# A change to a kernel

A Trainium2 kernel in raw Bass. Each change is traced through the code before it is run; then its result is given, and at the end why.

## The inputs

From the reference program:

~~~python
kernel_name = 'mk_gnn_ffn_d2_gnn_r8_13be2c'
~~~

The reference program's inputs, by name, type and shape:

~~~text
x: float32 [2500, 1024]
src: int32 [40000]
dst: int32 [40000]
edge_weight: float32 [40000]
L0_gnn_W: float32 [1024, 1024]
L0_ffn_ln1_g: float32 [1024]
L0_ffn_ln1_b: float32 [1024]
L0_ffn_w1: float32 [512, 1024]
L0_ffn_b1: float32 [512]
L0_ffn_ln2_g: float32 [512]
L0_ffn_ln2_b: float32 [512]
L0_ffn_w2: float32 [1024, 512]
L0_ffn_b2: float32 [1024]
L1_gnn_W: float32 [4, 1024, 256]
L1_gnn_a_l: float32 [4, 256]
L1_gnn_a_r: float32 [4, 256]
L1_ffn_router_w: float32 [1024, 8]
L1_ffn_router_b: float32 [8]
L1_ffn_sw1: float32 [1024, 256]
L1_ffn_sb1: float32 [256]
L1_ffn_sw2: float32 [256, 1024]
L1_ffn_sb2: float32 [1024]
L1_ffn_rw1: float32 [8, 1024, 256]
L1_ffn_rb1: float32 [8, 256]
L1_ffn_rw2: float32 [8, 256, 1024]
L1_ffn_rb2: float32 [8, 1024]
~~~

## The kernel

This version passes the check below. Parts that the changes do not touch are left out, as marked.

~~~python
from contextlib import ExitStack
import concourse.bass as bass
from concourse import mybir
F32 = mybir.dt.float32
F32R = mybir.dt.float32r
BF16 = mybir.dt.bfloat16
I32 = mybir.dt.int32
U32 = mybir.dt.uint32
ALU = mybir.AluOpType
ACT = mybir.ActivationFunctionType
AX = mybir.AxisListType
P = 128
N_NODES = 2500
N_EDGES = 40000
D = 1024
KD = D // P
HALF = 512
EPS = 1e-5
NT = -(-N_NODES // P)
LAST = N_NODES - (NT - 1) * P
NPAD = NT * P
EP, EC = 125, 320
GT = 2
NG = (N_EDGES + NT * (GT * P - 1)) // (GT * P)
NE = NG * GT
# ... lines 26 to 28 left out
HEADS = 4
# ... lines 30 to 33 left out
NATIVE = 3
AHEAD = 4
EXPERTS = 8
EH = 256
TOPK = 2
NPAIR = NT * TOPK
PG = (N_NODES * TOPK + EXPERTS * (GT * P - 1)) // (GT * P)
PG += PG % 2
PT = PG * GT
# ... lines 43 to 47 left out
SPLIT_BEFORE = {max(0, at - 7): b for b, at in enumerate(BATCH_AT)}
TURN_BEFORE = {max(0, at - 5): b for b, at in enumerate(BATCH_AT)}
COPY_BEFORE = {max(0, at - 4): b for b, at in enumerate(BATCH_AT)}
# ... lines 51 to 59 left out
RING = 6
# ... lines 61 to 65 left out
    __getattr__ = dict.__getitem__
class Steps:
    def __init__(self, eng, sem):
        self.eng, self.sem, self.n = eng, sem, 0
    def done(self, ins):
        ins.then_inc(self.sem, 1)
        self.n = self.n + 1
    def link(self, ins):
        self.done(ins)
        self.eng.wait_ge(self.sem, self.n)
def at_least(eng, sem, value):
    if not isinstance(value, int) or value > 0:
        eng.wait_ge(sem, value)
class Item:
    def __init__(self, j, unroll, off):
        self.j, self.unroll, self.off = j, unroll, off
        self.i = j * unroll + off
    def buf(self, count):
# ... lines 84 to 90 stand in the diff
        def item(lag):
            if (first and b < lag) or (last and b >= lag):
                return None
            return Item(j, unroll, b - lag)
        body(item, b)
    for j in range(lead):
        for b in range(unroll):
            step(j, b, j == 0, False)
# ... lines 99 to 109 stand in the diff
        step(turns, b, False, True)
class Alloc:
    def __init__(self, nc, ctx):
        self.nc, self.ctx, self.sems = nc, ctx, []
        ctx.callback(self.end)
    def end(self):
        if self.sems:
            self.nc.clear_and_free_semaphores(self.sems)
            self.nc.all_engine_barrier()
    def sb(self, name, shape, dt=F32):
        return self.ctx.enter_context(self.nc.sbuf_tensor(name, shape, dt))
    def psum(self, name, shape, dt=F32):
        return self.ctx.enter_context(self.nc.psum_tensor(name, shape, dt))
    def sem(self, name):
        self.sems.append(self.nc.alloc_semaphore(name))
        return self.sems[-1]
def split_products(pe, out, lefts, rights, chunks, start=True, stop=True):
    for k in range(chunks):
        (lh, ll), (rh, rl) = lefts(k), rights(k)
        for n, (x, y) in enumerate(((lh, rh), (lh, rl), (ll, rh))):
            mm = pe.matmul(out, x, y, start=start and k == 0 and n == 0, stop=stop and k == chunks - 1 and n == 2)
    return mm
def stage_sort_and_project(nc, g):
    with ExitStack() as ctx:
        a = Alloc(nc, ctx)
        sb, sem = a.sb, a.sem
# ... lines 136 to 146 left out
        iota_g, iota_c, iota_r = sb("iota_g", [P, NG]), sb("iota_c", [P, NE]), sb("iota_r", [P, P])
# ... lines 148 to 151 left out
        ranked, of_group = sb("ranked", [P, 2, EC], I32), sb("of_group", [P, NG])
# ... lines 153 to 170 left out
        turned, z = a.psum("z0_turned", [P, 2, HALF]), a.psum("z0_z", [P, 2, HALF])
        counts, placed = a.psum("edge_counts", [P, HALF]), a.psum("placed", [P, 3, HALF])
# ... lines 173 to 179 left out
        (w_high, w_low, zeros_ready, lists_clear, pool_ready, iotas_ready, rows_ready, merge_used, in_row_ready, counted, v_done, x_in,
         pads_ready, abs_ready, sums_ready, quant_ready, quant_turned, quant_kept, to_row_ready, apart_ready,
         to_col_ready, placed_used) = (sem(n) for n in (
             "w_high w_low zeros_ready lists_clear pool_ready iotas_ready rows_ready merge_used in_row_ready counted v_done x_all_in "
             "x_pads_ready abs_ready sums_ready quant_ready quant_turned quant_kept to_row_ready apart_ready "
# ... lines 185 to 199 left out
        def _(sp):
            rows = lambda t: t.rearrange("(p c) -> p c", p=EP)
            sp.dma_start(dst_i[e, :], rows(g.dst)).then_inc(dst_in, 16)
            sp.dma_start(src_in[e, :], rows(g.src_in)).then_inc(edges_in, 16)
            sp.dma_start(w_in[e, :], rows(g.edge_weight)).then_inc(edges_in, 16)
# ... lines 205 to 210 left out
            def load_tile(n):
                count = LAST if n == NT - 1 else P
                at_least(sp, xn_ready, n - 1)
                sp.dma_start(x_ring[0:count, n % 2, :], g.x[n * P:n * P + count, :]).then_inc(x_ring_in[n % 2], 16)
# ... lines 215 to 249 left out
        def _(pool):
# ... lines 251 to 267 left out
            q.iota(iota_g[:], pattern=[[GT * P, NG]], base=0, channel_multiplier=0, **small).then_inc(iotas_ready, 1)
            pool.wait_ge(lists_clear, 16 * LISTS)
            pool.wait_ge(rows_ready, 1)
            for c in range(SCATTERED):
                k = c % LISTS
                at_least(pool, scattered[k], c // LISTS * 16)
                pool.indirect_dma_start(
                    out=g.lists[k], out_offset=bass.IndirectOffsetOnAxis(ap=row_i[0:EP, c:c + 1], axis=0),
                    in_=payload[0:EP, c, :], in_offset=None).then_inc(scattered[k], 16)
# ... lines 277 to 279 left out
        def _(pe):
# ... lines 281 to 297 left out
            def place_columns(columns):
                for j in columns:
                    pe.wait_ge(to_row_ready, j + 1)
                    pe.wait_ge(to_col_ready, j + 1)
                    for k, (bank, first, last) in enumerate(((0, True, True), (1, True, True), (2, True, False), (2, False, True))):
                        mm = t.matmul(placed[:, bank, 0:NE], to_row[e, j % RING, k, :], to_col[e, j % RING, :],
                                      start=j == 0 and first, stop=j == PLACED - 1 and last)
                    mm.then_inc(placed_used, 1)
# ... lines 306 to 334 left out
        def _(act):
# ... lines 336 to 338 left out
            def root(n):
                k = n % 2
                act.wait_ge(mv_ready, n + 1)
                s_.activation(std[:, k:k + 1], mv[:, k, 1:2], ACT.Sqrt, bias=g.eps[:, 0:1]).then_inc(std_ready, 1)
            for k in range(KD // 2):
                act.wait_ge(w_raw_in[k], 16)
                s_.copy(w_hi[:, 2 * k:2 * k + 2, :], w_raw[:, 2 * k:2 * k + 2, :]).then_inc(w_high, 1)
                if k == 1:
                    root(0)
            def apart(j):
                at_least(act, to_col_ready, j - 1)
                s_.activation(col_apart[e, j % 2, :], iota_c[e, :], ACT.Square, bias=minus_col[e, j:j + 1]).then_inc(apart_ready, 1)
            def to_columns(columns):
                for j in columns:
# ... lines 353 to 358 left out
                    act.wait_ge(apart_ready, j + 1)
                    at_least(act, placed_used, j - RING + 1)
                    s_.activation(to_col[e, j % RING, :], col_apart[e, j % 2, :], ACT.Relu, bias=ones_f[e, 0:1],
                                  scale=-1.0).then_inc(to_col_ready, 1)
            for s in range(SORT_STEPS):
                n = tile_of(s, 3)
                if n is not None:
                    act.wait_ge(z_ready, 2 * n + 2)
                    s_.copy(zout[:, n % 2, HALF:D], z[:, 1, :]).then_inc(z_copied, 1)
                n = tile_of(s, 1)
                if n is not None:
                    act.wait_ge(turned_ready, n + 1)
                    at_least(act, z_ready, 2 * (n - 1))
                    s_.copy(hi[:, n % 2].rearrange("p k n -> p (k n)"), turned[:].rearrange("p h n -> p (h n)")).then_inc(hi_ready, 1)
# ... lines 373 to 375 left out
                if n is not None:
# ... lines 377 to 380 left out
                    s_.activation(xn[:, k, :], x_ring[:, k, :], ACT.Identity, bias=nmr[:, k:k + 1],
                                  scale=rstd[:, k:k + 1]).then_inc(xn_ready, 1)
# ... lines 383 to 387 left out
                if n is not None:
                    act.wait_ge(z_ready, 2 * n + 1)
                    at_least(act, stored[n % 2], n // 2 * 16)
                    s_.copy(zout[:, n % 2, 0:HALF], z[:, 0, :]).then_inc(z_copied, 1)
                to_columns(columns[len(columns) // 2:])
                for m in quant_in(s):
                    act.wait_ge(quant_turned, m + 1)
                    if m < 4:
                        out = g.t1[:, :, m * P:(m + 1) * P]
                        src = turned[:].rearrange("p h (c n) -> p (h c) n", n=P)
                    else:
                        out = g.t2[:, :, (m - 4) * 2 * P:(m - 3) * 2 * P].rearrange("p c (a n) -> p a c n", a=2)
                        src = turned[:].rearrange("p a (c n) -> p a c n", n=P)
                    s_.copy(out, src).then_inc(quant_kept, 1)
        @block.vector
        def _(dve):
# ... lines 404 to 472 left out
            def to_rows(columns):
                for j in columns:
                    at_least(dve, placed_used, j - RING + 1)
                    v.scalar_tensor_tensor(out=to_row[e, j % RING], in0=iota_r[e].unsqueeze(1).to_broadcast([EP, 4, P]),
                                           scalar=at_row[e, j:j + 1],
                                           in1=held[e, j, :].unsqueeze(2).to_broadcast([EP, 4, P]),
                                           op0=ALU.is_equal, op1=ALU.mult).then_inc(to_row_ready, 1)
            def arrived(n):
                dve.wait_ge(raw_in[n % 2], 16 * (n // 2 + 1))
            def absolute_sum(m):
# ... lines 483 to 485 left out
                if m == 7:
                    dve.wait_ge(raw_used, SUMS + 8)
                    v.tensor_reduce(abs_all[:], abs_sum[:], AX.X, ALU.add).then_inc(abs_ready, 1)
# ... lines 489 to 573 left out
def gather_groups(nc, pool, r, g, table):
    for i in range(NG):
        at_least(pool, r.multiplied, i - 3)
        for q in range(GT):
            slot = i % 4 * GT + q
            pool.indirect_dma_start(
                out=r.rows[:, slot, :], out_offset=None, in_=table,
                in_offset=bass.IndirectOffsetOnAxis(ap=g.src[:, i * GT + q:i * GT + q + 1], axis=0),
            ).then_inc(r.gathered[slot], 16)
# ... lines 583 to 588 left out
            **{s: a.sem(f"g0_{s}") for s in ("multiplied", "pace")})
        share = a.sb("g0_share", [P, 4, P])
        goes = a.sb("g0_goes", [P, 4, P], F32R)
# ... lines 592 to 663 left out
def stage_first_ffn(nc, g):
    with ExitStack() as ctx:
        a = Alloc(nc, ctx)
        sb = lambda n, s, dt=F32: a.sb(f"f0_{n}", s, dt)
# ... lines 668 to 678 left out
        rows = sb("rows", [P, 2, D])
# ... lines 680 to 730 left out
        def _(pe):
# ... lines 732 to 748 left out
            for s in range(STEPS):
# ... lines 750 to 782 left out
                if n is not None:
# ... lines 784 to 792 left out
                    mm.then_inc(h2_ready, 1)
        @block.scalar
        def _(act):
            s_ = nc.scalar
            s_.copy(t1[:].rearrange("p c n -> p (c n)"), g.t1[:].rearrange("p c n -> p (c n)")).then_inc(t1_ready, 1)
# ... lines 798 to 804 left out
            for s in range(STEPS):
                if s <= 3:
                    high(s)
                for k, (first, end, at) in enumerate(FIRST_NORM):
                    if at == s:
                        act.wait_ge(mv_ready, end)
                        s_.activation(std[:, first:end], mv[:, first:end, 1], ACT.Sqrt, bias=eps_eps[:, 0:1],
                                      scale=1.0 + EPS).then_inc(std_ready, 1)
                for k, (first, end, at) in enumerate(SECOND_NORM):
                    if at == s:
                        act.wait_ge(mv2_ready, end)
                        s_.activation(std2[:, first:end], mv2[:, first:end, 1], ACT.Sqrt,
                                      bias=g.eps[:, 0:1]).then_inc(std2_ready, 1)
                n = tile_of(s, 0)
                if n is not None:
                    act.wait_ge(rstd_ready, 1 + max(k for k in range(len(FIRST_NORM)) if FIRST_NORM[k][0] <= n))
                    at_least(act, turned_ready, n - 1)
                    s_.activation(rows[:, n % 2, :], g.x_all[:, n, :], ACT.Identity, bias=nmr[:, n:n + 1],
                                  scale=rstd[:, n:n + 1]).then_inc(rows_ready, 1)
# ... lines 824 to 830 left out
                if n is not None:
# ... lines 832 to 835 left out
                    s_.activation(rows2[:, n % 2, :], hidden[:, n, :], ACT.Identity, bias=nmr2[:, n:n + 1],
                                  scale=rstd2[:, n:n + 1]).then_inc(rows2_ready, 1)
                n = tile_of(s, 2, 1)
                if n is not None:
# ... lines 840 to 843 left out
                    s_.copy(hi2[:, n % 2].rearrange("p k n -> p (k n)"), turned[:, n % 2, :]).then_inc(hi2_ready, 1)
# ... lines 845 to 933 left out
    done = Z_FIRST
# ... lines 935 to 938 left out
        done = upto
def stage_attention(nc, g):
    with ExitStack() as ctx:
        a = Alloc(nc, ctx)
        sb = lambda n, s, dt=F32: a.sb(f"t_{n}", s, dt)
# ... lines 944 to 956 left out
        apart = sb("apart", [P, 8, P], F32R)
# ... lines 958 to 964 left out
        PAIRS, SC = NT // GT, 4 * HEADS
# ... lines 966 to 985 left out
        def _(sp):
# ... lines 987 to 989 left out
            for k, (n, count) in enumerate(BLOCKS):
                sp.dma_start(g.place_rows[n:n + count, :], place_turned[0:count, k, :]).then_inc(places_stored, 16)
            sp.wait_ge(scores_done, 1)
            sp.dma_start(g.el.rearrange("(t p) h -> p t h", p=P), g.scores[:, :, 0:HEADS]).then_inc(el_stored, 16)
            for t in range(NT):
                sp.wait_ge(z_kept, 2 * t + 2)
                sp.dma_start(g.z1[t * P:(t + 1) * P, :], zout[:, t % 2, :]).then_inc(stored[t % 2], 16)
# ... lines 997 to 1000 left out
        def _(pool):
            q = nc.gpsimd
            pool.wait_ge(el_stored, 16)
            for n in range(NE):
                at_least(pool, taken, n - EL_LEAD)
                q.indirect_dma_start(
                    out=g.edge_el[:, n, :], out_offset=None, in_=g.el,
                    in_offset=bass.IndirectOffsetOnAxis(ap=g.src[:, n:n + 1], axis=0),
                ).then_inc(el_in[BATCH_OF[n]], 16)
        @block.tensor
        def _(pe):
# ... lines 1012 to 1021 left out
            def score_pair(i):
# ... lines 1023 to 1026 left out
                for c in range(KD):
                    for m, part in enumerate((pair_hi, pair_lo)):
                        mm = t.matmul(masked[0:SC, k, 0:GT * P], g.att[:, c, :], part[:, k, c, :],
                                      start=c == 0 and m == 0, stop=c == KD - 1 and m == 1)
                mm.then_inc(scores_ready, 1)
# ... lines 1032 to 1050 left out
            def z_product(j):
# ... lines 1052 to 1062 left out
                mm = t.matmul(z[:, h, :], left[:, k, c, :], right[:, c, h * HALF:(h + 1) * HALF],
                              start=c == 0 and part == 0, stop=c == KD - 1 and part == 2)
                if (j + 1) % (PRODUCTS // 2) == 0:
                    mm.then_inc(z_ready, 1)
                if j % PRODUCTS == PRODUCTS // 2 and n + 1 < NT:
                    turn_tile(n + 1, NT + n + 1)
            def turn_rows(b):
                pe.wait_ge(parts_ready, b + 1)
# ... lines 1071 to 1075 left out
            def mask_chunk(n):
# ... lines 1077 to 1079 left out
                pe.wait_ge(apart_ready, n + 1)
                at_least(pe, taken, n - 2)
                t.matmul(masked[:, n % 3, :], apart[:, n % 8, :], never[:].rearrange("p h n -> p (h n)"),
# ... lines 1083 to 1096 left out
        def _(act):
            s = nc.scalar
            def high(n, count):
                act.wait_ge(turned_ready, count + 1)
                if count < NT:
                    at_least(act, scores_ready, n // GT - 1)
                    s.copy(pair_hi[:, n // GT % 2, :, n % GT * P:(n % GT + 1) * P],
                           bank_of(count)[:].rearrange("p h (c n) -> p (h c) n", n=P)).then_inc(hi_ready, 1)
                else:
                    at_least(act, z_ready, 2 * (n - 1))
                    s.copy(hi[:, n % 2].rearrange("p k n -> p (k n)"),
                           bank_of(count)[:].rearrange("p h n -> p (h n)")).then_inc(hi_ready, 1)
            def normed(n):
                s.activation(g.x_all[:, n, :], g.x_all[:, n, :], ACT.Identity, bias=nmr[:, n:n + 1],
                             scale=rstd[:, n:n + 1]).then_inc(xn_odd, 1)
            s.activation(std[:], g.node_mv[:, :, 1], ACT.Sqrt, bias=g.eps[:, 0:1]).then_inc(std_ready, 1)
# ... lines 1113 to 1120 left out
            for k in range(KD // 2):
# ... lines 1122 to 1124 left out
                s.copy(w_hi[:, 2 * k:2 * k + 2, :], w_raw[:, 2 * k:2 * k + 2, :]).then_inc(w_high, 1)
            def keep(j):
# ... lines 1127 to 1129 left out
                s.copy(zout[:, n % 2, h * HALF:(h + 1) * HALF], z[:, h, :]).then_inc(z_kept, 1)
            def set_apart(n):
                at_least(act, masked_ready, n - 7)
                s.activation(apart[:, n % 8, :], g.iota1[:], ACT.Square,
                             bias=minus_place[:, n:n + 1]).then_inc(apart_ready, 1)
            def rows(b):
                act.wait_ge(rows_turned, b + 1)
                at_least(act, masked_ready, BATCH_AT[b - 1] if b else 0)
                s.copy(el_rows[0:2 * BATCH, b % 2, :], row_bank[0:2 * BATCH, :]).then_inc(rows_ready, 1)
            act.wait_ge(pick_ready, 1)
            ahead = 5
            for n, products in attention_turns():
# ... lines 1142 to 1144 left out
                else:
                    if n in COPY_BEFORE:
                        rows(COPY_BEFORE[n])
# ... lines 1148 to 1155 left out
        def _(dve):
            v = nc.vector
            st = Steps(dve, v_done)
            def low(n, count):
                dve.wait_ge(hi_ready, count + 1)
                if count < NT:
                    tokens = slice(n % GT * P, (n % GT + 1) * P)
                    at_least(dve, scores_ready, n // GT - 1)
                    v.tensor_tensor(pair_lo[:, n // GT % 2, :, tokens], bank_of(count)[:].rearrange("p h (c n) -> p (h c) n", n=P),
                                    pair_hi[:, n // GT % 2, :, tokens].bitcast(F32), ALU.subtract).then_inc(lo_ready, 1)
                    return
                v.tensor_tensor(lo[:, n % 2].rearrange("p k n -> p (k n)"), bank_of(count)[:].rearrange("p h n -> p (h n)"),
# ... lines 1168 to 1182 left out
            for k, (n, count) in enumerate(BLOCKS):
                v.tensor_copy(place_turned[0:count, k, :], row_bank[0:count, k * P:(k + 1) * P]).then_inc(places_kept, 1)
# ... lines 1185 to 1213 left out
            def parts(b):
# ... lines 1215 to 1218 left out
                edges = g.edge_el[:, chunks, :]
                whole = edges.rearrange("p n h -> p h n")
                st.link(v.tensor_scalar(far[:, 0:size], g.place[:, chunks], 0.0, -FAR, ALU.is_equal, ALU.mult))
                st.link(v.tensor_tensor(edges, edges, far[:, 0:size].unsqueeze(2).to_broadcast([P, size, HEADS]), ALU.add))
                st.link(v.tensor_copy(el_parts[:, b % 2, :, 0, 0:size], whole))
                v.tensor_tensor(el_parts[:, b % 2, :, 1, 0:size], whole, el_parts[:, b % 2, :, 0, 0:size].bitcast(F32),
                                ALU.subtract).then_inc(parts_ready, 1)
            def take(n):
                dve.wait_ge(masked_ready, n + 1)
                q = n % GT
                v.tensor_reduce(largest[:, q, :], masked[:, n % 3, :].rearrange("p (h n) -> p h n", h=HEADS), AX.X,
                                ALU.max).then_inc(taken, 1)
                if q == GT - 1:
                    tile = dve.value_load(g.ntile[0:1, n // GT:n // GT + 1], min_val=0, max_val=NT - 1)
                    to = by_flat[:, bass.ds(tile * HEADS, HEADS)]
# ... lines 1234 to 1239 left out
                        parts(SPLIT_BEFORE[n])
                    take(n)
                for j in products:
                    if j % PRODUCTS == PRODUCTS // 2:
                        m = j // PRODUCTS
                        if m + 1 < NT:
                            low(m + 1, NT + m + 1)
                        dve.wait_ge(turned_ready, min(NT + m + 2, 2 * NT))
                        v.memset(g.x_all[:, m, :], 0.0)
            er, shift = g.scores[:, :, HEADS:2 * HEADS], by_node[:]
            st.link(v.tensor_tensor(shift, shift, er, ALU.add))
            v.scalar_tensor_tensor(out=g.scores[:, :, 0:HEADS], in0=shift, scalar=SLOPE, in1=shift, op0=ALU.mult,
                                   op1=ALU.max)
def stage_second_graph(nc, g):
    with ExitStack() as ctx:
        a = Alloc(nc, ctx)
        r = Named(
            rows=a.sb("g1_rows", [P, 4 * GT, D]),
# ... lines 1258 to 1286 stand in the diff
            for j in range(NG // AHEAD):
                at_least(sp, comes_ready, AHEAD * (j - 1))
                rows = g.place_rows[j * AHEAD * GT:(j + 1) * AHEAD * GT, :].rearrange("n p -> (n p)")
# ... lines 1290 to 1296 stand in the diff
            act.wait_ge(parts_ready, 1)
# ... lines 1298 to 1340 stand in the diff
            parts_of = ((0, HALF), (HALF, NATIVE * HF))
            def high(it, c):
                first, last = parts_of[c]
                t.matmul(sums[:, it.buf(2), c, 0:last - first], goes[:, it.buf(4), 1, :], scaled_hi[:, it.buf(2), first:last],
                         start=True, stop=False)
            def whole(it, h, n, q, start, stop):
# ... lines 1347 to 1353 stand in the diff
                    pe.wait_ge(scaled_ready, it.i + 1)
                    at_least(pe, added, it.i - 1)
# ... lines 1356 to 1370 stand in the diff
                    pe.wait_ge(r.gathered[k * GT + 1], (it.turn(4) + 1) * 16)
                    pe.wait_ge(r.gathered[k * GT], (it.turn(4) + 1) * 16)
                    whole(it, NATIVE, HEADS, 1, True, False)
                    whole(it, NATIVE, NATIVE, 0, False, True)
                    high(it, 1)
                    pe.wait_ge(share_v, it.i + 1)
                    for h in range(NATIVE):
                        whole(it, h, h, 0, False, False)
                    pe.wait_ge(split_ready, it.i + 1)
                    for c, (first, last) in enumerate(parts_of):
# ... lines 1381 to 1404 stand in the diff
                    to, tot = flat[:, bass.ds(tile * D, D)], totals_flat[:, bass.ds(tile * HEADS, HEADS)]
                    dve.wait_ge(r.multiplied, it.i + 1)
# ... lines 1407 to 1425 stand in the diff
                                    ALU.is_equal).then_inc(goes_ready, 1)
                if it:
# ... lines 1428 to 1456 stand in the diff
    for m in range(EH // P):
        cols = slice(m * P, (m + 1) * P)
        mm = split_products(t, out[:, m * GT * P:(m + 1) * GT * P], lambda c: (w_hi[:, c, cols], w_lo[:, c, cols]),
                            lambda c: (x_hi[:, c, :], x_lo[:, c, :]), KD)
    return mm
def expert_output(t, out, h_hi, h_lo, w_hi, w_lo, q):
    tokens = slice(q * P, (q + 1) * P)
    for h in range(2):
        cols = slice(h * HALF, (h + 1) * HALF)
        mm = split_products(t, out[:, h, :], lambda m: (h_hi[:, m, tokens], h_lo[:, m, tokens]),
                            lambda m: (w_hi[:, m, cols], w_lo[:, m, cols]), EH // P)
    return mm
def stage_shared_expert(nc, g):
    with ExitStack() as ctx:
        a = Alloc(nc, ctx)
        sb = lambda n, s, dt=F32: a.sb(f"s_{n}", s, dt)
        w1_hi, w1_lo = sb("w1_hi", [P, KD, EH], F32R), sb("w1_lo", [P, KD, EH], F32R)
        w2_hi, w2_lo = sb("w2_hi", [P, 2, D], F32R), sb("w2_lo", [P, 2, D], F32R)
# ... lines 1475 to 1477 left out
        x2, rows, kept = sb("x2", [P, 4, D]), sb("rows", [P, 2, GT, D]), sb("kept", [P, NT // GT, GT * P])
        raw_of = kept[:].rearrange("p i n -> p (i n)")[:, 0:GT * D], rows[:, 1].rearrange("p q d -> p (q d)")
# ... lines 1480 to 1485 left out
        turned, y = a.psum("s_turned", [P, 2, HALF]), a.psum("s_y", [P, GT, 2, HALF])
        hidden, logits = a.psum("s_hidden", [P, 2, GT * P]), a.psum("s_logits", [P, HALF])
# ... lines 1488 to 1499 left out
        def _(sp):
# ... lines 1501 to 1516 left out
            for s in range(STEPS):
# ... lines 1518 to 1521 left out
                if i is not None:
                    sp.wait_ge(m.rows_ready, (i + 1) * GT)
                    sp.dma_start(g.xn3[i * GT * P:(i + 1) * GT * P, :].rearrange("(q p) d -> p q d", p=P),
                                 rows[:, i % 2]).then_inc(rows_out[i % 2], 16)
# ... lines 1526 to 1544 left out
        def _(pe):
            t = nc.tensor
            def turn(i, q):
                n = i * GT + q
                pe.wait_ge(m.rows_ready, n + 1)
                at_least(pe, m.lo_ready, n)
                for c in range(KD):
                    tr = t.transpose(turned[:, c // 4, (c % 4) * P:(c % 4 + 1) * P], rows[:, i % 2, q, c * P:(c + 1) * P],
                                     g.ident[:])
                tr.then_inc(m.turned_ready, 1)
            def output(i, q):
# ... lines 1556 to 1560 left out
                for h in range(2):
                    cols = slice(h * HALF, (h + 1) * HALF)
                    mm = split_products(t, y[:, q, h, :], h_part, lambda c: (w2_hi[:, c, cols], w2_lo[:, c, cols]), 2)
                mm.then_inc(m.y_ready, 1)
            for s in range(STEPS):
# ... lines 1566 to 1572 left out
                for q in range(GT):
                    i = pair_of(s, 2)
                    if i is not None:
                        turn(i, q)
# ... lines 1577 to 1580 left out
                if i is not None:
# ... lines 1582 to 1586 left out
                    for c in range(2):
                        cols = slice(c * P, (c + 1) * P)
                        mm = split_products(t, hidden[:, c, :], lambda k: (w1_hi[:, k, cols], w1_lo[:, k, cols]),
                                       lambda k: (hi[:, k, :], lo[:, k, :]), KD)
                    mm.then_inc(m.hidden_ready, 1)
# ... lines 1592 to 1594 left out
                    for k in range(KD):
                        t.matmul(logits[parts, 0:GT * P], rw_parts[:, k, :], hi[:, k, :], start=k == 0, stop=False)
                        mm = t.matmul(logits[0:EXPERTS, 0:GT * P], rw_hi[:, k, :], lo[:, k, :], start=False, stop=k == KD - 1)
                    mm.then_inc(m.logit_ready, 1)
        @block.scalar
        def _(act):
            s_ = nc.scalar
            def high(i, q):
                act.wait_ge(m.turned_ready, i * GT + q + 1)
                at_least(act, m.logit_ready, i)
                s_.copy(hi[:, :, q * P:(q + 1) * P], turned[:].rearrange("p h (c n) -> p (h c) n", n=P)).then_inc(m.hi_ready, 1)
            def normed(i, q):
# ... lines 1607 to 1613 left out
                s_.activation(rows[:, i % 2, q, :], g.x_all[:, n, :], ACT.Identity, bias=nmr[:, n:n + 1],
                              scale=rstd[:, n:n + 1]).then_inc(m.rows_ready, 1)
            def high_parts(k):
                act.wait_ge(raw_in[k], 16)
                s_.copy((w1_hi, w2_hi)[k][:].rearrange("p a b -> p (a b)"), raw_of[k]).then_inc(m.w_high, 1)
            high_parts(0)
            for s in range(STEPS):
                for q in range(GT):
# ... lines 1622 to 1625 left out
                    if i is not None:
                        if q == 0:
                            act.wait_ge(m.mv_ready, (i + 1) * GT)
                            s_.activation(std[:, i * GT:(i + 1) * GT], mv[:, i * GT:(i + 1) * GT, 1], ACT.Sqrt,
                                          bias=g.eps[:, 0:1]).then_inc(m.std_ready, 1)
                        normed(i, q)
                if s == 1:
                    high_parts(1)
                    act.wait_ge(m.small_in, 64)
                    s_.copy(rw_hi[:], rw[:]).then_inc(m.w_high, 1)
                i = pair_of(s, 2)
                if i is not None:
                    act.wait_ge(m.hidden_ready, i + 1)
                    for c in range(2):
                        at_least(act, m.split_ready, 2 * (i - 1) + c + 1)
                        s_.activation(act_out[:, c, :], hidden[:, c, :], ACT.Gelu, bias=bias1[:, c:c + 1]).then_inc(m.act_ready, 1)
                    act.wait_ge(m.logit_ready, i + 1)
                    s_.copy(kept[parts, i, :], logits[parts, 0:GT * P]).then_inc(m.logit_kept, 1)
# ... lines 1644 to 1731 left out
def stage_route(nc, g):
    with ExitStack() as ctx:
        a = Alloc(nc, ctx)
        sb = lambda n, s, dt=F32: a.sb(f"r_{n}", s, dt)
# ... lines 1736 to 1798 left out
        def _(act):
            act.wait_ge(shifted, 1)
            nc.scalar.activation(probs[:], probs[:], ACT.Exp).then_inc(exps, 1)
            act.wait_ge(is_col_ready, 1)
            for c in range(NPAIR):
                for k in range(2):
                    nc.scalar.activation(at_pair[:, c, 1 + k, :], is_col[:, c, :], ACT.Copy,
                                         scale=prob_parts[:, k, c:c + 1].bitcast(F32)).then_inc(probs_placed, 1)
        @block.tensor
        def _(pe):
# ... lines 1809 to 1817 left out
            for n, m in enumerate(ORDER):
# ... lines 1819 to 1821 left out
                for c in range(m * STEP, (m + 1) * STEP):
                    last = n == len(ORDER) - 1 and c == (m + 1) * STEP - 1
                    if m < PAIR_STEPS:
                        mm = t.matmul(sorted_pairs[:, 0:3 * PT], at_row[:, c, :],
                                      at_pair[:, c].rearrange("p a n -> p (a n)"), start=c == 0, stop=last)
                    else:
                        mm = t.matmul(sorted_pairs[:, 0:PT], at_row[:, c, :], at_spare[:, c - NPAIR, :], start=False,
                                      stop=last)
            mm.then_inc(pairs_sorted, 1)
# ... lines 1831 to 1948 left out
        sb = lambda n, s, dt=F32: a.sb(f"e_{n}", s, dt)
# ... lines 1950 to 1953 left out
        rows = g.shared[:].rearrange("p (k q d) -> p k q d", k=2, q=GT)
# ... lines 1955 to 1964 left out
        gathered = [[a.sem(f"e_gathered{k}{q}") for q in range(GT)] for k in range(2)]
# ... lines 1966 to 2161 left out
def build(nc, x, src, dst, edge_weight, W0, ln1_g, ln1_b, w1, b1, ln2_g, ln2_b, w2, b2, W1, a_l, a_r,
# ... lines 2163 to 2165 left out
    g = Named(
# ... lines 2167 to 2171 left out
        place_rows=nc.dram_tensor("place_rows", [NE, P], BF16, kind="Internal").ap(),
# ... lines 2173 to 2179 left out
        g.src = a.sb("edge_src", [P, NE], I32)
# ... lines 2181 to 2185 left out
        g.unit, g.scale = a.sb("unit", [P, 2]), a.sb("scale", [P, 2])
# ... lines 2187 to 2195 left out
        g.edge_el = shared[:, ends[1]:ends[2]].rearrange("p (t h) -> p t h", t=NE)
# ... lines 2197 to 2235 left out
~~~

## The check

Each version is built for the chip and then run in the instruction-level simulator with its race detector on. The run must end, and the outputs must be finite and agree with the reference within bounds. A version can fail by a data race, a semaphore race, a deadlock, NaN or inf, wrong values, a read of memory that it has not written, or a refusal by the build. The simulator fills memory that was never written with NaN and refuses most reads of bytes that still belong to an earlier tile.

## Change 1, to the kernel above

~~~diff
--- before.py
+++ after.py
@@ -84,7 +84,7 @@
         return self.off % count
     def turn(self, count):
         return self.j * (self.unroll // count) + self.off // count
-def in_steps(eng, count, unroll, body, steps=None, per_step=0, lead=1):
+def in_steps(eng, count, unroll, body, steps=None, per_turn=0, lead=1):
     turns = count // unroll
     assert turns * unroll == count
     def step(j, b, first, last):
@@ -99,11 +99,11 @@
     entry = steps.n if steps else 0
     with eng.Fori(lead, turns - 1) as j:
         if steps:
-            steps.n = entry + (j - lead) * (unroll * per_step)
+            steps.n = entry + (j - lead) * per_turn
         for b in range(unroll):
             step(j, b, False, False)
     if steps:
-        steps.n = entry + (turns - 1 - lead) * unroll * per_step
+        steps.n = entry + (turns - 1 - lead) * per_turn
     for b in range(unroll):
         step(turns - 1, b, False, False)
     for b in range(unroll):
@@ -1258,29 +1258,29 @@
             gathered=[a.sem(f"g1_gathered{k}") for k in range(4 * GT)],
             **{s: a.sem(f"g1_{s}") for s in ("multiplied", "pace")})
         goes = a.sb("g1_goes", [P, 4, GT, P], F32R)
-        comes = a.sb("g1_comes", [P, 2, GT, P], F32R)
+        comes = a.sb("g1_comes", [P, 4, GT, P], F32R)
         place_of = a.sb("g1_place_of", [P, 2, AHEAD * GT * P], BF16)
-        apart = a.sb("g1_apart", [P, 2, GT * P])
-        lanes, minus_lane, one = a.sb("g1_lanes", [P, P]), a.sb("g1_minus_lane", [P, 1]), a.sb("g1_one", [P, 1])
+        lanes, lane = a.sb("g1_lanes", [P, P]), a.sb("g1_lane", [P, 1])
         parts = a.sb("g1_parts", [P, NT, 2, 2 * HEADS], F32R)
         node = a.sb("g1_node", [P, 4, 2, 2 * HEADS], F32R)
-        factor = a.sb("g1_factor", [P, 4, GT, HEADS])
-        of_node, score = a.sb("g1_of_node", [P, GT, 2 * HEADS]), a.sb("g1_score", [P, GT, HEADS])
+        factor = a.sb("g1_factor", [P, 2 * AHEAD, GT, HEADS])
+        of_node, score = a.sb("g1_of_node", [P, AHEAD * GT, 2 * HEADS]), a.sb("g1_score", [P, AHEAD * GT, HEADS])
         share = a.sb("g1_share", [P, 2, HEADS + 1, P])
         scaled_hi, scaled_lo = a.sb("g1_scaled_hi", [P, 2, D], F32R), a.sb("g1_scaled_lo", [P, 2, D], F32R)
         of_edge_bank = a.psum("g1_of_edge", [P, HALF])
-        of_edge = of_edge_bank[:, 0:GT * 4 * HEADS].rearrange("p (q n) -> p q n", q=GT)
+        of_edge = of_edge_bank[:, 0:2 * AHEAD * GT * 4 * HEADS].rearrange("p (k q n) -> p k q n", k=2 * AHEAD, q=GT)
         place_in = [a.sem(f"g1_place_in{k}") for k in range(2)]
         sums, totals = a.psum("g1_sums", [P, 2, 2, HALF]), a.psum("g1_totals", [P, 2, HALF])
-        (parts_ready, goes_ready, apart_ready, comes_ready, node_ready, of_edge_ready, score_ready, factor_ready,
+        (lane_ready, parts_ready, goes_ready, comes_ready, node_ready, of_edge_ready, score_ready, factor_ready,
          share_v, share_a, scaled_ready, split_ready, added, v_done) = (
             a.sem(f"g1_{n}") for n in (
-                "parts_ready", "goes_ready", "apart_ready", "comes_ready", "node_ready", "of_edge_ready",
+                "lane_ready", "parts_ready", "goes_ready", "comes_ready", "node_ready", "of_edge_ready",
                 "score_ready", "factor_ready", "share_v", "share_a", "scaled_ready",
                 "split_ready", "added", "v_done"))
         flat = g.x_all[:].rearrange("p t d -> p (t d)")
         totals_flat = g.sums[:].rearrange("p t h -> p (t h)")
         parts_flat = parts[:].rearrange("p t a h -> p (t a h)")
+        SCORED, SCALED, SUMMED, KEPT = AHEAD + 1, AHEAD + 2, AHEAD + 3, AHEAD + 4
         block = ctx.enter_context(nc.Block())
         @block.sync
         def _(sp):
@@ -1290,7 +1290,34 @@
                 sp.dma_start(place_of[:, j % 2, :], rows.partition_broadcast(P)).then_inc(place_in[j % 2], 16)
         @block.gpsimd
         def _(pool):
-            gather_groups(nc, pool, r, g, g.z1)
+            q = nc.gpsimd
+            def gather(i):
+                at_least(pool, r.multiplied, i - 3)
+                for c in range(GT):
+                    slot = i % 4 * GT + c
+                    q.indirect_dma_start(
+                        out=r.rows[:, slot, :], out_offset=None, in_=g.z1,
+                        in_offset=bass.IndirectOffsetOnAxis(ap=g.src[:, i * GT + c:i * GT + c + 1], axis=0),
+                    ).then_inc(r.gathered[slot], 16)
+            def come(i):
+                if i >= NG:
+                    return
+                if i % AHEAD == 0:
+                    pool.wait_ge(place_in[i // AHEAD % 2], (i // AHEAD // 2 + 1) * 16)
+                at_least(pool, of_edge_ready, i - 3)
+                at = i % AHEAD * GT * P
+                q.tensor_scalar(comes[:, i % 4].rearrange("p q n -> p (q n)"),
+                                place_of[:, i // AHEAD % 2, at:at + GT * P], lane[:, 0:1], None,
+                                ALU.is_equal).then_inc(comes_ready, 1)
+            for i in range(NG):
+                gather(i)
+                if i == 0:
+                    pool.wait_ge(lane_ready, 1)
+                if i < AHEAD:
+                    come(2 * i)
+                    come(2 * i + 1)
+                else:
+                    come(i + AHEAD)
         @block.scalar
         def _(act):
             s = nc.scalar
@@ -1298,43 +1325,35 @@
             def body(item, b):
                 it = item(0)
                 if it:
-                    k, m, at = it.buf(4), it.buf(2), it.off % AHEAD * GT * P
-                    act.wait_ge(place_in[it.off // AHEAD], (it.j + 1) * 16)
-                    s.activation(apart[:, m, :], place_of[:, it.off // AHEAD, at:at + GT * P], ACT.Square,
-                                 bias=minus_lane[:, 0:1]).then_inc(apart_ready, 1)
                     at_least(act, of_edge_ready, it.i - 3)
                     act.sem_inc(r.pace, 1)
                     tile = act.value_load(g.ntile[0:1, bass.ds(it.i, 1)], min_val=0, max_val=NT - 1)
-                    s.copy(node[:, k].rearrange("p a h -> p (a h)"),
+                    s.copy(node[:, it.buf(4)].rearrange("p a h -> p (a h)"),
                            parts_flat[:, bass.ds(tile * 4 * HEADS, 4 * HEADS)]).then_inc(node_ready, 1)
-                    act.wait_ge(apart_ready, it.i + 1)
-                    at_least(act, of_edge_ready, it.i - 1)
-                    s.activation(comes[:, m].rearrange("p q n -> p (q n)"), apart[:, m, :], ACT.Relu, bias=one[:, 0:1],
-                                 scale=-1.0).then_inc(comes_ready, 1)
-                it = item(2)
+                it = item(SCALED)
                 if it:
-                    k, m = it.buf(4), it.buf(2)
+                    k, m, f = it.buf(4), it.buf(2), it.buf(2 * AHEAD)
                     act.wait_ge(r.gathered[k * GT + 1], (it.turn(4) + 1) * 16)
-                    act.wait_ge(factor_ready, it.i + 1)
+                    act.wait_ge(factor_ready, it.turn(AHEAD) + 1)
                     act.wait_ge(goes_ready, it.i + 1)
                     at_least(act, r.multiplied, it.i - 1)
                     for h in range(NATIVE):
                         cols = slice(h * HF, (h + 1) * HF)
                         ins = s.activation(scaled_hi[:, m, cols], r.rows[:, k * GT + 1, cols], ACT.Copy,
-                                           scale=factor[:, k, 1, h:h + 1])
+                                           scale=factor[:, f, 1, h:h + 1])
                     ins.then_inc(scaled_ready, 1)
-                    for n, q, h in ((2, 0, 2), (3, 0, 3), (4, 1, NATIVE)):
+                    for n, q, h in ((1, 0, 1), (2, 0, 2), (3, 0, 3), (4, 1, NATIVE)):
                         ins = s.activation(share[:, m, n, :], goes[:, k, q, :].bitcast(F32), ACT.Copy,
-                                           scale=factor[:, k, q, h:h + 1])
+                                           scale=factor[:, f, q, h:h + 1])
                     ins.then_inc(share_a, 1)
-                it = item(1)
-                if it:
-                    k = it.buf(4)
-                    act.wait_ge(score_ready, it.i + 1)
-                    at_least(act, r.multiplied, it.i - 3)
-                    s.activation(factor[:, k].rearrange("p q h -> p (q h)"), score[:].rearrange("p q h -> p (q h)"),
-                                 ACT.Exp).then_inc(factor_ready, 1)
-            in_steps(act, NG, 2 * AHEAD, body, lead=1)
+                it = item(SCORED)
+                if it and it.off % AHEAD == 0:
+                    f = it.buf(2 * AHEAD)
+                    act.wait_ge(score_ready, it.turn(AHEAD) + 1)
+                    at_least(act, r.multiplied, it.i - AHEAD)
+                    s.activation(factor[:, f:f + AHEAD].rearrange("p k q h -> p (k q h)"),
+                                 score[:].rearrange("p q h -> p (q h)"), ACT.Exp).then_inc(factor_ready, 1)
+            in_steps(act, NG, 2 * AHEAD, body, lead=2)
         @block.tensor
         def _(pe):
             t = nc.tensor
@@ -1347,7 +1366,7 @@
                 t.matmul(sums[:, it.buf(2), h // 2, h % 2 * HF:(h % 2 + 1) * HF], share[:, it.buf(2), n, :],
                          r.rows[:, it.buf(4) * GT + q, h * HF:(h + 1) * HF], start=start, stop=stop)
             def body(item, b):
-                it = item(3)
+                it = item(SUMMED)
                 if it:
                     k, m = it.buf(4), it.buf(2)
                     pe.wait_ge(goes_ready, it.i + 1)
@@ -1356,15 +1375,15 @@
                     high(it, 0)
                 it = item(1)
                 if it:
-                    m = it.buf(2)
                     pe.wait_ge(comes_ready, it.i + 1)
                     pe.wait_ge(node_ready, it.i + 1)
-                    at_least(pe, score_ready, it.i)
+                    if it.off % AHEAD == 0:
+                        at_least(pe, score_ready, it.turn(AHEAD) - 1)
                     for q in range(GT):
-                        mm = t.matmul(of_edge[:, q, :], comes[:, m, q, :], node[:, it.buf(4)].rearrange("p a h -> p (a h)"),
-                                      start=True, stop=True)
+                        mm = t.matmul(of_edge[:, it.buf(2 * AHEAD), q, :], comes[:, it.buf(4), q, :],
+                                      node[:, it.buf(4)].rearrange("p a h -> p (a h)"), start=True, stop=True)
                     mm.then_inc(of_edge_ready, 1)
-                it = item(3)
+                it = item(SUMMED)
                 if it:
                     k, m = it.buf(4), it.buf(2)
                     pe.wait_ge(share_a, it.i + 1)
@@ -1381,24 +1400,22 @@
                         t.matmul(sums[:, m, c, 0:last - first], goes[:, k, 1, :], scaled_lo[:, m, first:last],
                                  start=False, stop=True)
                     for q in range(GT):
-                        mm = t.matmul(totals[:, m, 0:HEADS], goes[:, k, q, :].bitcast(F32), factor[:, k, q, :],
-                                      start=q == 0, stop=q == GT - 1)
+                        mm = t.matmul(totals[:, m, 0:HEADS], goes[:, k, q, :].bitcast(F32),
+                                      factor[:, it.buf(2 * AHEAD), q, :], start=q == 0, stop=q == GT - 1)
                     mm.then_inc(r.multiplied, 1)
-            in_steps(pe, NG, 4, body, lead=2)
+            in_steps(pe, NG, 2 * AHEAD, body, lead=2)
         @block.vector
         def _(dve):
             v = nc.vector
             st = Steps(dve, v_done)
             st.link(v.tensor_tensor(lanes[:], g.ident[:], g.iota1[:], ALU.mult))
-            st.link(v.tensor_reduce(minus_lane[:], lanes[:], AX.X, ALU.add))
-            st.done(v.tensor_scalar(minus_lane[:], minus_lane[:], -1.0, None, ALU.mult))
-            st.done(v.memset(one[:], 1.0))
+            v.tensor_reduce(lane[:], lanes[:], AX.X, ALU.add).then_inc(lane_ready, 1)
             st.link(v.tensor_copy(parts[:, :, 0, :], g.scores[:]))
             v.tensor_tensor(parts[:, :, 1, :], g.scores[:], parts[:, :, 0, :].bitcast(F32),
                             ALU.subtract).then_inc(parts_ready, 1)
             flat_score = score[:].rearrange("p q h -> p (q h)")
             def body(item, b):
-                it = item(4)
+                it = item(KEPT)
                 if it:
                     m = it.buf(2)
                     tile = dve.value_load(g.ntile[0:1, bass.ds(it.i, 1)], min_val=0, max_val=NT - 1)
@@ -1407,19 +1424,22 @@
                     at_least(dve, added, it.i)
                     v.tensor_tensor(tot, tot, totals[:, m, 0:HEADS], ALU.add)
                     v.tensor_tensor(to, to, sums[:, m].rearrange("p h n -> p (h n)"), ALU.add).then_inc(added, 1)
-                new, it, old = item(0), item(1), item(2)
+                new, old = item(SCORED), item(SCALED)
+                it = new if new and new.off % AHEAD == 0 else None
                 if it:
-                    dve.wait_ge(of_edge_ready, it.i + 1)
-                    st.done(v.tensor_reduce(of_node[:], of_edge.rearrange("p q (a h) -> p q h a", a=2), AX.X, ALU.add))
+                    f = it.buf(2 * AHEAD)
+                    dve.wait_ge(of_edge_ready, it.i + AHEAD)
+                    st.done(v.tensor_reduce(of_node[:], of_edge[:, f:f + AHEAD].rearrange("p k q (a h) -> p (k q) h a", a=2),
+                                            AX.X, ALU.add))
                 if new:
                     at_least(dve, r.multiplied, new.i - 3)
                     dve.sem_inc(r.pace, 1)
                     v.tensor_scalar(goes[:, new.buf(4), 0, :], g.iota1[:], g.place[:, bass.ds(new.i * GT, 1)], None,
                                     ALU.is_equal)
                 if it:
-                    at_least(dve, factor_ready, it.i)
+                    at_least(dve, factor_ready, it.turn(AHEAD))
                     dve.wait_ge(v_done, st.n)
-                    st.done(v.tensor_tensor(score[:], g.edge_el[:, bass.ds(it.i * GT, GT), :],
+                    st.done(v.tensor_tensor(score[:], g.edge_el[:, bass.ds(it.i * GT, AHEAD * GT), :],
                                             of_node[:, :, HEADS:2 * HEADS], ALU.add))
                 if new:
                     v.tensor_scalar(goes[:, new.buf(4), 1, :], g.iota1[:], g.place[:, bass.ds(new.i * GT + 1, 1)], None,
@@ -1428,29 +1448,26 @@
                     dve.wait_ge(v_done, st.n)
                     st.done(v.scalar_tensor_tensor(out=flat_score, in0=flat_score, scalar=SLOPE, in1=flat_score,
                                                    op0=ALU.mult, op1=ALU.max))
-                def shared_out(h):
-                    return v.tensor_scalar(share[:, old.buf(2), h, :], goes[:, old.buf(4), 0, :].bitcast(F32),
-                                           factor[:, old.buf(4), 0, h:h + 1], None, ALU.mult)
                 if old:
+                    k, m, f = old.buf(4), old.buf(2), old.buf(2 * AHEAD)
                     dve.wait_ge(goes_ready, old.i + 1)
-                    dve.wait_ge(factor_ready, old.i + 1)
+                    dve.wait_ge(factor_ready, old.turn(AHEAD) + 1)
                     at_least(dve, r.multiplied, old.i - 1)
-                    shared_out(0)
+                    v.tensor_scalar(share[:, m, 0, :], goes[:, k, 0, :].bitcast(F32), factor[:, f, 0, 0:1], None,
+                                    ALU.mult).then_inc(share_v, 1)
                 if it:
                     dve.wait_ge(v_done, st.n)
                     v.tensor_tensor(score[:], score[:], of_node[:, :, 0:HEADS], ALU.subtract).then_inc(score_ready, 1)
                 if old:
-                    k, m = old.buf(4), old.buf(2)
-                    shared_out(1).then_inc(share_v, 1)
                     dve.wait_ge(scaled_ready, old.i + 1)
                     for h in range(NATIVE):
                         cols = slice(h * HF, (h + 1) * HF)
                         ins = v.scalar_tensor_tensor(out=scaled_lo[:, m, cols], in0=r.rows[:, k * GT + 1, cols],
-                                                     scalar=factor[:, k, 1, h:h + 1],
+                                                     scalar=factor[:, f, 1, h:h + 1],
                                                      in1=scaled_hi[:, m, cols].bitcast(F32), op0=ALU.mult,
                                                      op1=ALU.subtract)
                     ins.then_inc(split_ready, 1)
-            in_steps(dve, NG, 4, body, st, 3, lead=2)
+            in_steps(dve, NG, 2 * AHEAD, body, st, 6, lead=2)
 def split_vector(v, low, whole, high, ready):
     v.tensor_tensor(low, whole, high.bitcast(F32), ALU.subtract).then_inc(ready, 1)
 def expert_hidden(t, out, w_hi, w_lo, x_hi, x_lo):
~~~

### Trace

1. Hunks in order.
- `in_steps`: `per_step` becomes `per_turn`, the total of `v_done` per turn.
- Allocations: `comes` 4 slots, `factor` 8, `of_node` and `score` hold 8 chunks; `apart`, `minus_lane`, `one`, `apart_ready` go; `lane`, `lane_ready` come. `of_edge` becomes 8 slots of `of_edge_bank`. Lags SCORED=5, SCALED=6, SUMMED=7, KEPT=8.
- Pool: inlines the gather and writes `comes` by `is_equal` from `place_of`.
- ACT: loses Square/Relu, takes `share` slot 1, runs Exp once per 4 groups, lead 2.
- PE: unroll 8, lag 7, `of_edge` slot `buf(8)`, weaker `score_ready` wait.
- DVE: batched scores, lags 5, 6, 8, unroll 8, `per_turn` 6.

2. Counts. NT=20; NG=(40000+20·255)//256=45100//256=176. 176/8=22 turns, so the assert holds. DVE does three `st.done` per batch, two batches per turn: 6, which matches `per_turn`.

3. Do the lags fit `item`? It returns None for `first and b < lag` or `last and b >= lag`. Lag 8 with unroll 8: first turn none, last turn all of b=0..7 with off −8..−1, i=176−8..175. `buf` and `turn` use Python floor arithmetic: off=−4, `turn(4)`=2j−1=i//4, `buf(8)`=4. Batches fall at off%4==0 with lag 5: b=1 (off −4) and b=5 (off 0). In the last turn b=1 gives batch 43. All 176 items are covered. With lead 2, the `Fori` starts at j=2, so i≥8 and symbolic waits such as `it.i - 3` and `turn(AHEAD) - 1` are positive.

4. `comes` on Pool. Order: gather0, come0, come1, gather1, come2, come3, … gather3, come6, come7, gather4, come8, … come(i+4). Every index 0..175 occurs once, in order. The write waits `of_edge_ready >= i-3`, meaning PE finished group i−4, the earlier user of slot i%4. The `place_in` wait: i=0 slot 0 at 16, i=4 slot 1 at 16, i=8 slot 0 at 32, matching SP's j%2. SP's refill of j waits `comes_ready >= 4(j-1)`, all reads of batch j−2. `lane` is written before `lane_ready`, which Pool waits on. `is_equal` against lane gives the same one-hot as Relu(1−(place−lane)²) for integer values. All operands are SBUF, so GpSimd can reach them; the float32r output from Pool has no printed precedent, and the Trainium skill does not say whether it is legal.

5. Deadlock through Pool? gather(i) needs `multiplied >= i-3`, group i−4 summed, at PE step i+3. Before that increment, the step runs `of_edge` for item i+2, needing comes up to i+2. Before gather(i) Pool has issued come up to i+3. For i=4: come0..7 issued, PE step 7 needs come6, which waits `of_edge_ready >= 3`. come(i+4) needs `of_edge` of item i, at PE step i+1, which sums only up to group i−6, with gathers long issued. ACT node(i+2) at its step i+2 follows scaled items up to i−5. No cycle here.

6. Deadlock through DVE? `new` at step s writes `goes` for i=s−5 after `multiplied >= i-3`: group i−4, PE step i+3, which needs `share_v`, `split_ready` of i−4 from DVE step i+2, earlier than step i+5. `added` for i−2 comes at DVE step i+6; PE needs it at step i+7 for group i. DVE at step i+6 waits `multiplied >= i-1`, PE step i+5. The batch at item i=4c: DVE step i+5 waits `of_edge_ready >= i+4`, PE step i+4. ACT Exp at step i+5 waits `score_ready` from DVE step i+5, which waits `factor_ready >= c` from ACT step i+1. In DVE step i+5 the `old` item is i−1, needing factor batch c−1 and `scaled_ready`, issued by ACT in step i+5 before the Exp. That ACT work needs `goes_ready >= i` from DVE step i+4. The chains all point backwards.

7. `factor` reuse. Exp of batch at i overwrites slots of groups i−8..i−5 and waits `multiplied >= i-4`, group i−5 finished. That multiply follows `share_a`, `share_v`, `split_ready` waits, covering ACT and DVE reads. `score` is rewritten after `factor_ready >= c`. PE reads `factor` after `share_a`, whose writer waited on `factor_ready`. These orders hold.

8. `share` slot 1 moves to ACT. PE reads it after `share_a >= i+1`; ACT writes after `multiplied >= i-1`. The increment sits on the last of four activations on the same FIFO queue. Closed by those two waits.

9. `of_edge` by address. Size: 8·2·16=256 fp32, inside one 512-wide bank. PE at batch c waits `score_ready >= c-1`, so batch c−2 is scored; its reduce precedes `score_ready` through the `v_done` waits. Batch c reuses the slots of c−2, so the same columns are protected. Every matmul has `start=True, stop=True`, so cleared bits cost no data.

10. `of_edge` by bank. Before the change `at_least(pe, score_ready, it.i)` held the matmul for item i until DVE had read item i−1, so writes and reads of the bank alternated. Now run batch 0: DVE step 5 waits `of_edge_ready >= 4` and reduces slots 0..3. PE step 5 writes item 4 into slot 4 with the wait `score_ready >= turn(4)-1 = 0`, which `at_least` drops. Its other waits are `comes_ready >= 5` and `node_ready >= 5`; come4 waits `of_edge_ready >= 1`, node4 the same, neither involving the DVE reduce. So the PE write to columns 128..159 and the DVE read of columns 0..127 are both released by PE's item 3 and nothing orders them. Item 5 (step 6) is likewise free; PE first meets a DVE-dependent wait at step 7 (`goes_ready >= 1`). All these accesses span 128 partitions of the one bank `of_edge_bank`.

11. Is a different address in the same bank harmless? The Trainium skill, "PSUM — Partial Sum Buffer", states that two engines on the same bank and quadrant collide even at disjoint columns, and that guarding must be by bank, not by address. This kernel is raw Bass, so no scheduler adds an edge.

12. Middle and last trips. Batch c read at DVE step 4c+5; PE item 4c+4 at step 4c+5 waits only `score_ready >= c`, batch c−1. Its preceding `high` for group 4c−2 waits `added >= 4c-3`, from DVE step 4c+4, before the reduce. So the pair stays unordered for c=0..42. For c=43 no later write exists.

13. Weighing. No deadlock, count error or unwritten read was found; the Pool float32r write is an open legality point without evidence against it. The unordered PE write and DVE read of `of_edge_bank` exist on every schedule from batch 0 onward. Whether the detector tracks by bank is not printed, but the check counts a bank conflict as a data race. The forecast is a data race by PSUM bank conflict in `stage_second_graph`.

Verdict before the run: it fails with a data race (chance of passing: 17 in 100).

### Result

The version failed with a data race.

~~~text
PsumBankConflict: PSUM bank conflict (core 0): PE WRITE(g1_of_edge) and the earlier DVE READ(g1_of_edge) both use PSUM bank 0, partitions 0-31, and nothing orders them: the earlier instruction is DVE instruction #2302 and engine PE is only synchronized with DVE instructions through #2301.
Prior Instruction I-23079 : DVE TensorReduce wait:S[g1_of_edge_ready]>=4 out=[dt.float32@g1_of_node_set:[[64, 128], [1, 64]]] in=[dt.float32@g1_of_edge_set:[[512, 128], [16, 8], [1, 8], [8, 2]]] op=AluOpType.add axis=AxisListType.X  update:S[g1_v_done]++1
Current Instruction I-22297 :  PE Matmult wait:S[g1_node_ready]>=5 out=[dt.float32@g1_of_edge_set+128:[[512, 128], [1, 16]]] in=[dt.float32r@g1_node_set:[[64, 128], [1, 16]], dt.float32r@g1_comes_set:[[1024, 128], [1, 128]]] start_tensor_calc=True stop_tensor_calc=True tile_size=(128, 128) tile_position=(0, 0) 
~~~

## Trying a fix

Step 10 found this fault: DVE #2302 is the TensorReduce released by `of_edge_ready` >= 4, and PE's Matmult at column offset 128 is slot 4, synchronized only through #2301. A repair must put successive batches in different banks; `sums` and `totals` use six, so two fit.

~~~diff
--- before.py
+++ after.py
@@ -1268,6 +1268,6 @@
         share = a.sb("g1_share", [P, 2, HEADS + 1, P])
         scaled_hi, scaled_lo = a.sb("g1_scaled_hi", [P, 2, D], F32R), a.sb("g1_scaled_lo", [P, 2, D], F32R)
-        of_edge_bank = a.psum("g1_of_edge", [P, HALF])
-        of_edge = of_edge_bank[:, 0:2 * AHEAD * GT * 4 * HEADS].rearrange("p (k q n) -> p k q n", k=2 * AHEAD, q=GT)
+        of_edge_bank = a.psum("g1_of_edge", [P, 2, HALF])
+        of_edge = of_edge_bank[:, :, 0:AHEAD * GT * 4 * HEADS].rearrange("p b (k q n) -> p b k q n", k=AHEAD, q=GT)
         place_in = [a.sem(f"g1_place_in{k}") for k in range(2)]
         sums, totals = a.psum("g1_sums", [P, 2, 2, HALF]), a.psum("g1_totals", [P, 2, HALF])
@@ -1381,5 +1381,5 @@
                         at_least(pe, score_ready, it.turn(AHEAD) - 1)
                     for q in range(GT):
-                        mm = t.matmul(of_edge[:, it.buf(2 * AHEAD), q, :], comes[:, it.buf(4), q, :],
+                        mm = t.matmul(of_edge[:, it.buf(2 * AHEAD) // AHEAD, it.buf(AHEAD), q, :], comes[:, it.buf(4), q, :],
                                       node[:, it.buf(4)].rearrange("p a h -> p (a h)"), start=True, stop=True)
                     mm.then_inc(of_edge_ready, 1)
@@ -1430,5 +1430,5 @@
                     f = it.buf(2 * AHEAD)
                     dve.wait_ge(of_edge_ready, it.i + AHEAD)
-                    st.done(v.tensor_reduce(of_node[:], of_edge[:, f:f + AHEAD].rearrange("p k q (a h) -> p (k q) h a", a=2),
+                    st.done(v.tensor_reduce(of_node[:], of_edge[:, f // AHEAD].rearrange("p k q (a h) -> p (k q) h a", a=2),
                                             AX.X, ALU.add))
                 if new:
~~~

Batch c now uses bank c % 2. While DVE reduces it, PE may write only batch c+1 in the other bank. Batch c+2 returns to the first bank after `score_ready >= c+1`, which follows the reduce of batch c. Each bank holds 4·2·16 = 128 columns, and the stage uses 2+4+2 = 8 banks, exactly the PSUM size. No wait changes, so no new deadlock appears. A second fault hidden behind the first remains the main risk. Chance of passing: 84 in 100.

The patched version passed the check.

The run confirms that separate banks cure the conflict and that no further fault shows under the check; nothing was run on a chip. The patch changes no wait and adds no order, so PE's writes for batch c+1 may still overlap DVE's reduce of batch c. The one thing it gives up is the last free bank of this stage: all eight are now in use. No other printed place needs the same mend. The "must" in the try is too strong: a wait that holds PE's first write of batch c+1 until DVE has reduced batch c would also keep the two accesses apart in one bank, but it would give up the overlap (not run).

## Why change 1 failed

The rule is in the message and in the Trainium skill, "PSUM — Partial Sum Buffer": two engines on one bank and quadrant collide even at disjoint columns, so the guard has to go by bank.

Before the change, `at_least(pe, score_ready, it.i)` held each write until DVE had scored the item before it, so writes and reads of the bank alternated.

A chip would be harmed when the two overlap: the skill page reports `PSUM_COLLISION` and mostly wrong data for the colliding read (not run).

The trace in hindsight. Step 10 decided it, and step 11 gave the bank rule. Step 10 is false in "PE first meets a DVE-dependent wait at step 7": at step 1, `comes_ready >= 1` and `node_ready >= 1` already depend on DVE through `lane_ready` and `parts_ready`; those increments precede the reduce, so the finding stands. The message settles step 13's doubt: the detector tracks by bank. Step 4's doubt on the float32r output from Pool is settled for the build and the check, since the patched version keeps that line; on a chip, not run.

To carry over. When a change double-buffers a PSUM tensor by columns and loosens a wait between two engines that use it, check that accesses left unordered fall in different banks or in different 32-partition quadrants, not merely at different addresses.
